# A change to a kernel

A Trainium2 kernel in raw Bass. Each change is traced through the code before it is run; then its result is given, and at the end why.

## The inputs

From the reference program:

~~~python
kernel_name = 'mk_sandwich_d1_jaxref_r8_49f40a'
~~~

The reference program's inputs, by name, type and shape:

~~~text
L0_attn_x: float32 [8, 512, 128]
L0_attn_w_qkv: float32 [128, 6144]
L0_attn_w_out: float32 [1024, 128]
L0_ffn_router_W: float32 [128, 15]
L0_ffn_router_b: float32 [15]
L0_ffn_sW1: float32 [128, 128]
L0_ffn_sb1: float32 [128]
L0_ffn_sW2: float32 [128, 128]
L0_ffn_sb2: float32 [128]
L0_ffn_eW1: float32 [15, 128, 128]
L0_ffn_eb1: float32 [15, 128]
L0_ffn_eW2: float32 [15, 128, 128]
L0_ffn_eb2: float32 [15, 128]
~~~

## The kernel

This version passes the check below. Parts that the changes do not touch are left out, as marked.

~~~python
import concourse.bass as bass
from concourse import mybir
from contextlib import ExitStack
P = 128
B, S, D = 8, 512, 128
H = 8
NT = S // P
E = 15
EA = E + 1
TOPK = 3
SCALE = float(D) ** -0.5
EPS = 1e-5
MASKED = -1e30
BIG = 3e38
F32 = mybir.dt.float32
F32R = mybir.dt.float32r
FFN_HEAD = 4
LOOP_HEAD = 6
P_GROUPS = [3], [2], [1, 0]
ROWS = [3, 2, 1, 0]
QKVS = dict(qu=0, ku=1, vu=2, q=3, k=4, v=5)
def castle_moe(nc, x, w_qkv, w_out, router_w, router_b, s_w1, s_b1, s_w2, s_b2, e_w1, e_b1, e_w2, e_b2, out):
    ALU, ACT, AX = mybir.AluOpType, mybir.ActivationFunctionType, mybir.AxisListType
    ctx = ExitStack()
    with ctx:
        def sb(name, shape, dt=F32):
            return ctx.enter_context(nc.sbuf_tensor(name, shape, dt))
        def sem(name):
            return ctx.enter_context(nc.semaphore(name))
# ... lines 30 to 41 left out
        SILU_ROW = (NT - 1) * P
        SILU_SIZE = (NT - 1) * S + P
# ... lines 44 to 63 left out
        rw, rb = sb("rw", [P, E]), sb("rb", [P, E])
# ... lines 65 to 76 left out
        y_t, y_hi, y_lo = sb("y_t", [P, S]), sb("y_hi", [P, S], F32R), sb("y_lo", [P, S], F32R)
# ... lines 78 to 82 left out
        bank = [ctx.enter_context(nc.psum_tensor(f"bank{n}", [P, 512], F32)) for n in range(8)]
        b_att, b_q, b_u, b_la = bank[0], bank[1], bank[2], bank[3]
        b_rows, b_pt = bank[4:6], bank[6:8]
        VALUES_V = [1, 3, 8, 9, 10, 11, 12, 13]
        VALUES_A = [0, 2, 4, 5, 6, 7, 14, 15]
        VALUE_BANK = [5, 4, 7, 5, 4, 7, 5, 4, 7, 4, 5, 0, 1, 7, 6, 0]
        YE_BANK = [bank[6], bank[7], bank[3], bank[1]]
        CW_BEFORE, BIAS_BEFORE = 3, 5
        b_cw = bank[2]
        def value_bank(k):
            return bank[VALUE_BANK[k]]
# ... lines 94 to 102 left out
        for n in QKVS:
            s["w_" + n] = sem("w_" + n)
        def p_blocks(dst, src, rows):
            at = 0
            for i in rows:
                n = min(i + 1, NT - 1)
                yield (dst[:, i * P:i * P + 9 * P].rearrange("p (j q) -> p j q", j=3)[:, 0:n, 0:P] if i <= 1 else
                       dst[:, P:10 * P].rearrange("p (j q) -> p j q", j=3)[:, 0:n, (i - 1) * P:i * P],
                       src[:, at:at + n * P].rearrange("p (j q) -> p j q", q=P))
                at += (i + 1) * P
        def p_bank(h, n):
            return (b_pt[0], b_pt[1], b_u if h >= H - 2 else b_q)[n]
        def normalise(dst, tiles, which=range(NT)):
            for t in which:
                last = nc.vector.tensor_scalar(dst[:, t, :], tiles[t], mv[:, t, 0:1], rstd[:, t:t + 1], ALU.subtract, ALU.mult)
            return last
# ... lines 119 to 126 left out
        PRODUCT_BANK = [2, 3, 0, 6, 7, 1]
# ... lines 128 to 130 left out
        def _(sp):
            for n in order[0:2] + ["vu"] + order[2:]:
                if n == order[1]:
                    sp.dma_start(x_in[:, :, :], xv[0]).then_inc(s["x_loaded"], 16)
                sp.dma_start(w_raw[n], w_qkv[:, QKVS[n] * 1024:(QKVS[n] + 1) * 1024]).then_inc(s["w_" + n], 16)
            sp.dma_start(wo_raw[:, :, :], w_out.rearrange("(h p) n -> p h n", p=P)).then_inc(s["w_loaded"], 16)
            sp.dma_start(w1_raw[:, 0:E, :], e_w1.rearrange("e d n -> d e n")).then_inc(s["ffn_loaded"], 16)
            sp.dma_start(w1_raw[:, E, :], s_w1).then_inc(s["ffn_loaded"], 16)
            sp.dma_start(w2[:, 0:E, :], e_w2.rearrange("e d n -> d e n")).then_inc(s["ffn_loaded"], 16)
            sp.dma_start(w2[:, E, :], s_w2).then_inc(s["ffn_loaded"], 16)
            sp.dma_start(b1_raw[0:E, :], e_b1).then_inc(s["ffn_loaded"], 16)
            sp.dma_start(b1_raw[E:EA, :], s_b1.rearrange("(a n) -> a n", a=1)).then_inc(s["ffn_loaded"], 16)
            sp.dma_start(b2[0:E, :], e_b2).then_inc(s["ffn_loaded"], 16)
            sp.dma_start(b2[E:EA, :], s_b2.rearrange("(a n) -> a n", a=1)).then_inc(s["ffn_loaded"], 16)
            sp.dma_start(rw[:, :], router_w).then_inc(s["ffn_loaded"], 16)
            sp.dma_start(rb[:, :], router_b.partition_broadcast(P)).then_inc(s["stored"], 16)
            def load_x(b):
                sp.wait_ge(s["xn_ready"], b)
                sp.dma_start(x_in[:, :, :], xv[b]).then_inc(s["x_loaded"], 16)
            def load_residual(b):
                sp.wait_ge(s["x1_ready"], b)
                sp.dma_start(x_res[:, :, :], xv[b]).then_inc(s["res_loaded"], 16)
            def store(b):
                sp.wait_ge(s["result_ready"], b + 1)
                sp.dma_start(ov[b], result[:, :, :]).then_inc(s["stored"], 16)
            load_x(1)
            sp.dma_start(x_res[:, :, :], xv[0]).then_inc(s["res_loaded"], 16)
            with sp.Fori(0, B - 2) as b:
                load_x(b + 2)
                load_residual(b + 1)
                store(b)
            load_residual(B - 1)
            store(B - 2)
            store(B - 1)
            sp.wait_ge(s["stored"], 16 * (B + 1))
        @block.gpsimd
        def _(pool):
# ... lines 168 to 174 left out
            g.memset(half_power[:, :], -0.5).then_inc(s["consts_made"], 1)
            g.memset(cw[:, :, E:EA], 1.0).then_inc(s["consts_made"], 1)
            pool.wait_ge(s["consts_made"], 5)
            g.affine_select(out=ident[:, :], in_=ident[:, :], compare_op=ALU.not_equal, fill=1.0, base=0,
# ... lines 179 to 183 left out
            def inv_sqrt(n):
                pool.wait_ge(s["var_ready"], n)
                g.tensor_tensor(rstd[:, :], var_eps[:, :], half_power[:, :], ALU.pow).then_inc(s["rstd_ready"], 1)
            def whole(dst, hi, lo):
                return g.tensor_tensor(dst, hi.bitcast(F32), lo.bitcast(F32), ALU.add)
            def whole_x(n):
                pool.wait_ge(s["xlo_made"], n)
                whole(xn_t[:, :], xn_hi[:, :], xn_lo[:, :]).then_inc(s["xt_moved"], 1)
            def whole_y(b):
                pool.wait_ge(s["ylo_made"], b + 1)
                whole(y_t[:, :], y_hi[:, :], y_lo[:, :]).then_inc(s["yt_moved"], 1)
            def finish(b):
                pool.wait_ge(s["stored"], 16 * b + 16)
                pool.wait_ge(s["normed_made"], 2 * b + 2)
                g.tensor_tensor(result[:, :, :], normed[:, :, :], x1[:, :, :], ALU.add).then_inc(s["result_ready"], 1)
            def add_attention(b):
                pool.wait_ge(s["res_loaded"], 16 * b + 16)
                pool.wait_ge(s["normed_made"], 2 * b + 1)
                g.tensor_tensor(x1[:, :, :], normed[:, :, :], x_res[:, :, :], ALU.add).then_inc(s["x1_ready"], 1)
            def mask_silu(h):
                pool.reg_add(silu_count, silu_count, 1)
                pool.wait_ge(s["consts_made"], 8)
                pool.wait_ge(s["silu_made"], silu_count)
                g.affine_select(out=diag[h % 2], in_=diag[h % 2], compare_op=ALU.is_ge, fill=MASKED, base=0,
                                pattern=[[0, NT], [-1, P]], channel_multiplier=1).then_inc(s["silu_masked"], 1)
            def head(b, h, masks=True, norm=None, routing=None):
                for n, i in enumerate(ROWS):
                    if n == 2 and routing is not None:
                        mask_ties(routing)
                    pool.reg_add(row_count, row_count, 1)
                    pool.wait_ge(s["consts_made"], 8)
                    pool.wait_ge(s["inv_made"], row_count)
                    g.tensor_scalar(probs[i], probs[i], row_inv[:, i:i + 1], 1.0,
                                    ALU.mult, ALU.mult).then_inc(s["row_normed"], 1)
                if norm is not None:
                    inv_sqrt(norm)
                if masks:
                    mask_silu(h + 1)
            def mask_ties(b):
                pool.wait_ge(s["ties_ready"], b + 1)
                pairs = [P, NT, E, E]
                g.tensor_tensor(tied[:, :, :, :], ties[:, :, :].unsqueeze(2).to_broadcast(pairs),
                                lower[:, :, :].unsqueeze(1).to_broadcast(pairs), ALU.mult).then_inc(s["ties_masked"], 1)
# ... lines 227 to 231 left out
            for h in range(LOOP_HEAD):
                head(0, h)
                if h < 2:
                    pool.wait_ge(s["w1_hi_made"], 1)
                    e = slice(h * EA // 2, (h + 1) * EA // 2)
                    g.tensor_tensor(w1_lo[:, e, :], w1_raw[:, e, :], w1_hi[:, e, :].bitcast(F32), ALU.subtract)\
                        .then_inc(s["w1_lo_made"], 1)
            with pool.Fori(0, B - 1) as b:
                for h in range(LOOP_HEAD, H):
                    head(b, h, masks=h < H - 1, norm=4 * b + 2 if h == H - 2 else None)
                whole_x(b + 2)
                inv_sqrt(4 * b + 3)
                mask_silu(0)
                add_attention(b)
                for h in range(LOOP_HEAD):
                    head(b + 1, h, norm={0: 4 * b + 4, FFN_HEAD: 4 * b + 5}.get(h), routing=b if h == 3 else None)
                    if h == 1:
                        whole_y(b)
                    if h == FFN_HEAD + 1:
                        finish(b)
            for h in range(LOOP_HEAD, H):
                head(B - 1, h, masks=h < H - 1)
            inv_sqrt(4 * B - 2)
            inv_sqrt(4 * B - 1)
            whole_y(B - 1)
            mask_ties(B - 1)
            inv_sqrt(4 * B)
        @block.tensor
        def _(pe):
            mm = nc.tensor.matmul
            def mm3(dst, a_hi, a_lo, c_hi, c_lo, start=True, stop=True, skip=False):
                mm(dst, a_lo, c_hi, start=start, stop=False, skip_group_check=skip)
                mm(dst, a_hi, c_lo, start=False, stop=False, skip_group_check=skip)
                return mm(dst, a_hi, c_hi, start=False, stop=stop, skip_group_check=skip)
            def tile(t):
                return slice(t * P, (t + 1) * P)
            def transpose_x():
                for t in range(NT):
                    last = nc.tensor.transpose(b_q[:, tile(t)], xn[:, t, :], ident[:, :])
                last.then_inc(s["xt_made"], 1)
            def value_group(k, b):
                before = [n for n in range(k) if VALUE_BANK[n] == VALUE_BANK[k]]
                if before:
                    wait_values(before[-1], b)
                elif VALUE_BANK[k] == 1:
                    pe.wait_ge(s["qlo_made"], H * b + 1)
                if k == 14:
                    pe.wait_ge(s["b1_moved"], 1)
                    if not isinstance(b, int):
                        pe.wait_ge(s["normed_made"], 2 * b - 1)
                hi, lo = ((wu_hi, wu_lo), (wv_hi, wv_lo))[k // 8]
                t, half = (k % 8) // 2, k % 2
                c = slice(half * 512, half * 512 + 512)
                mm3(value_bank(k)[:, :], xn_hi[:, tile(t)], xn_lo[:, tile(t)], hi[:, c], lo[:, c])\
                    .then_inc(s["val_made"], 1)
            def wait_values(k, b):
                if k in VALUES_V:
                    pe.wait_ge(s["val_moved_v"], len(VALUES_V) * b + VALUES_V.index(k) + 1)
                else:
                    pe.wait_ge(s["val_moved_a"], len(VALUES_A) * b + VALUES_A.index(k) + 1)
            def project_u(h):
                c = slice(h * D, (h + 1) * D)
                mm3(b_u[:, :], mu_hi[:, c], mu_lo[:, c], xn_hi[:, :], xn_lo[:, :]).then_inc(s["u_made"], 1)
            def project_q(h):
                c = slice(h * D, (h + 1) * D)
                mm3(b_q[:, :], mq_hi[:, c], mq_lo[:, c], xn_hi[:, :], xn_lo[:, :]).then_inc(s["q_made"], 1)
# ... lines 298 to 306 left out
            def lookahead_sum(h, g1):
                pe.wait_ge(s["la_made"], g1)
                for t in range(NT):
                    last = mm(b_la[:, tile(t)], la_t[:, t, :], vu[:, t, h * D:(h + 1) * D], start=True, stop=True)
                last.then_inc(s["su_made"], 1)
            def score_row(n):
                i = ROWS[n]
                w = (i + 1) * P
                mm3(b_rows[n % 2][:, 0:w], q_hi[:, tile(i)], q_lo[:, tile(i)], xn_hi[:, 0:w], xn_lo[:, 0:w])\
                    .then_inc(s["row_made"], 1)
            def transpose_rows(rows, dst, signal=True):
                at = 0
                for i in rows:
                    for j in range(i + 1):
                        last = nc.tensor.transpose(dst[:, at:at + P], probs[i][:, tile(j)], ident[:, :])
                        at += P
                last.then_inc(s["pt_made"], 1)
            def attend(h, j, first=False, end=False):
                c = slice(h * D, (h + 1) * D)
                if j == NT - 1:
                    return mm(b_att[:, j * P:S], vp_last[:, c], p_last[h % 2], start=first, stop=end, skip_group_check=True)
                at = slice(4 * j * P, (3 * j + NT) * P)
                return mm3(b_att[:, j * P:S], vp_hi[:, j, c], vp_lo[:, j, c], p_hi[h % 2][:, at], p_lo[h % 2][:, at],
                           start=first, stop=end, skip=True)
            def hidden_layer(e):
                mm3(b_rows[e % 2][:, :], w1_hi[:, e, :], w1_lo[:, e, :], y_hi[:, :], y_lo[:, :]).then_inc(s["hid_made"], 1)
            def output_layer(b, e):
                pe.wait_ge(s["hid_ready"], EA * b + e + 1)
                if e < 4 and not isinstance(b, int):
                    if e == 2:
                        pe.wait_ge(s["silu_made"], H * b + H + FFN_HEAD + 1)
                    else:
                        pe.wait_ge(s["pt_moved"], 3 * (H * b + H + FFN_HEAD) - {0: 2, 1: 1, 3: 0}[e])
                if e >= 4:
                    pe.wait_ge(s["ye_added"], EA * b + e - 3)
                for t in range(NT):
                    last = mm(YE_BANK[e % 4][:, tile(t)], hidden[e % 2][:, tile(t)], w2[:, e, :], start=True, stop=True)
                last.then_inc(s["ye_made"], 1)
            pe.wait_ge(s["consts_made"], 8)
            for k in range(10):
# ... lines 347 to 349 left out
                if k >= 4:
                    pe.wait_ge(s["wt_moved_a" if k % 2 == 0 else "wt_moved_v"], (k - 4) // 2 + 1)
                for n in range(4):
                    c = (half * 4 + n) * D
# ... lines 354 to 359 left out
            for name, left, right in products:
                moved = (left if right is None else right) + 1
                pe.wait_ge(s["wt_moved_a"], moved)
                pe.wait_ge(s["wt_moved_v"], moved)
                if right is None:
                    pe.wait_ge(s["w_loaded"], 16)
                    pe.wait_ge(s["xlo_made"], 1)
                for half in range(2):
                    for n in range(4):
                        h = half * 4 + n
                        rhs = wo_raw[:, h, :] if right is None else w_t[:, right, h * D:(h + 1) * D]
                        last = mm(bank[PRODUCT_BANK[k]][:, tile(n)], w_t[:, left, h * D:(h + 1) * D], rhs, start=True, stop=True)
                    last.then_inc(s["prod_made"], 1)
                    k += 1
            def head(b, h, finishing=None, finished=None):
                g0 = H * b + h
                pe.wait_ge(s["qlo_made"], g0 + 1)
                if h == 0:
                    wait_values(9, b)
                score_row(0)
                if h == 0:
                    wait_values(10, b)
                score_row(1)
                if finished is not None and h == FFN_HEAD:
                    pe.wait_ge(s["ye_added"], EA * finished + EA - 1)
                if h < H - 1:
                    lookahead_logits(g0 + 2)
                if h >= 2:
                    pe.wait_ge(s["pt_moved"], 3 * g0 - 1)
                    attend(h - 1, 2)
                    attend(h - 1, 3)
                if finishing is not None and h == 2:
                    router_logits(finishing)
                pe.wait_ge(s["row_maxed"], 4 * g0 + 1)
                score_row(2)
                pe.wait_ge(s["row_maxed"], 4 * g0 + 2)
                score_row(3)
                if h == 0:
                    value_group(14, b)
                    value_group(15, b)
                if h == 1:
                    wait_values(15, b)
                if h:
                    pe.wait_ge(s["pt_moved"], 3 * g0)
                    attend(h - 1, 0, first=h == 1)
                if h == H - 1 and not isinstance(b, int):
                    pe.wait_ge(s["xn_ready"], b + 2)
                    transpose_x()
                if finishing is not None and h == 1:
                    transpose_x1n(finishing, b_u)
                if h < H - 1:
                    lookahead_sum(h + 1, g0 + 2)
                    project_q(h + 1)
                if finishing is not None and h == 2:
                    pe.wait_ge(s["logits_moved"], finishing + 1)
                pe.wait_ge(s["row_normed"], 4 * g0 + 1)
                if h == 0:
# ... lines 417 to 423 left out
                transpose_rows(P_GROUPS[1], b_pt[1])
                if h < H - 2 and not (finishing is not None and h == 1):
                    project_u(h + 2)
                if h == 1:
                    attend(h - 1, 2)
                    attend(h - 1, 3)
                if finishing is not None and h == 1:
                    pe.wait_ge(s["ylo_made"], finishing + 1)
                    project_u(h + 2)
                if h < H - 2:
                    pe.wait_ge(s["qlo_made"], g0 + 2)
                pe.wait_ge(s["row_normed"], 4 * g0 + 4)
                transpose_rows(P_GROUPS[2], p_bank(h, 2))
            def transpose_x1n(b, dst):
                pe.wait_ge(s["x1n_ready"], b + 1)
                for t in range(NT):
                    last = nc.tensor.transpose(dst[:, tile(t)], x1n[:, t, :], ident[:, :])
                last.then_inc(s["yt_made"], 1)
            def router_logits(b):
                pe.wait_ge(s["yt_moved"], b + 1)
                for t in range(NT):
                    c = slice(t * 16, t * 16 + E)
                    last = mm(b_u[:, c], y_t[:, tile(t)], rw[:, :], start=True, stop=True)
                last.then_inc(s["logits_made"], 1)
            def transpose_gates(b):
                pe.wait_ge(s["cw_ready"], b + 1)
                if not isinstance(b, int):
                    pe.wait_ge(s["u_moved"], H * b + H + FFN_HEAD + 2)
                for t in range(NT):
                    last = nc.tensor.transpose(b_cw[0:EA, tile(t)], cw[:, t, :], ident[:, :])
                last.then_inc(s["cwt_made"], 1)
            def gated_biases(b):
                pe.wait_ge(s["cwt_moved"], b + 1)
                for t in range(NT):
                    last = mm(b_cw[:, tile(t)], cw_t[:, tile(t)], b2[:, :], start=True, stop=True)
                last.then_inc(s["bias_made"], 1)
            def experts(b):
                pe.wait_ge(s["w1_lo_made"], 2)
                pe.wait_ge(s["b1_moved"], 1)
                hidden_layer(0)
                hidden_layer(1)
                for e in range(EA):
                    if e == CW_BEFORE:
                        transpose_gates(b)
                    if e == BIAS_BEFORE:
                        gated_biases(b)
                    output_layer(b, e)
                    if e + 2 < EA:
                        hidden_layer(e + 2)
            def attend_last(b):
                pe.wait_ge(s["pt_moved"], 3 * (H * b + H) - 1)
                attend(H - 1, 2)
                attend(H - 1, 3)
                pe.wait_ge(s["pt_moved"], 3 * (H * b + H))
                attend(H - 1, 0)
                attend(H - 1, 1, end=True).then_inc(s["att_made"], 1)
            def attention_tokens(b):
                pe.wait_ge(s["att_moved"], b + 1)
                for t in range(NT):
                    last = nc.tensor.transpose(b_pt[0][:, tile(t)], att_t[:, tile(t)], ident[:, :])
                last.then_inc(s["atok_made"], 1)
            pe.wait_ge(s["splits_made"], 1)
# ... lines 486 to 496 left out
            wait_values(7, 0)
            lookahead_sum(0, 1)
            project_u(1)
            for k in range(12, 14):
                value_group(k, 0)
            pe.wait_ge(s["ffn_loaded"], 16 * 9)
            nc.tensor.transpose(b_pt[0][:, 0:EA], b1_raw[:, :], ident[0:EA, 0:EA]).then_inc(s["b1_made"], 1)
            for h in range(LOOP_HEAD):
                head(0, h)
            with pe.Fori(0, B - 1) as b:
                for h in range(LOOP_HEAD, H):
                    head(b, h)
                pe.wait_ge(s["xlo_made"], b + 2)
                value_group(0, b + 1)
                value_group(1, b + 1)
                pe.wait_ge(s["pt_moved"], 3 * (H * b + H) - 1)
                value_group(2, b + 1)
                value_group(3, b + 1)
                attend_last(b)
# ... lines 516 to 523 left out
                value_group(8, b + 1)
                wait_values(3, b + 1)
                wait_values(7, b + 1)
                lookahead_sum(0, H * b + H + 1)
                project_u(1)
                for k in range(9, 14):
                    value_group(k, b + 1)
                for h in range(FFN_HEAD):
                    head(b + 1, h, finishing=b)
                pe.wait_ge(s["qlo_made"], H * (b + 1) + FFN_HEAD + 1)
                experts(b)
                for h in range(FFN_HEAD, LOOP_HEAD):
                    head(b + 1, h, finished=b)
            for h in range(LOOP_HEAD, H):
                head(B - 1, h)
            attend_last(B - 1)
            attention_tokens(B - 1)
            transpose_x1n(B - 1, b_u)
            router_logits(B - 1)
            experts(B - 1)
        @block.scalar
        def _(act):
            a = nc.scalar.activation
            def move_x(n):
                act.wait_ge(s["xt_made"], n)
                a(xn_hi[:, :], b_q[:, :], ACT.Copy).then_inc(s["xhi_made"], 1)
            def move_values(k, made):
                act.wait_ge(s["val_made"], made)
                t, half = (k % 8) // 2, k % 2
                c = slice(half * 512, half * 512 + 512)
                if 8 <= k < 14:
                    a(vp_hi[:, t, c], value_bank(k)[:, :], ACT.Copy).then_inc(s["val_hi"], 1)
                else:
                    a(vu[:, t, c] if k < 8 else vp_last[:, c], value_bank(k)[:, :], ACT.Copy).then_inc(s["val_moved_a"], 1)
            def move_u(g1):
                act.wait_ge(s["u_made"], g1)
                a(qu_t[:, :], b_u[:, :], ACT.Copy).then_inc(s["u_moved"], 1)
            def q_high(g1):
                act.wait_ge(s["q_made"], g1)
                a(q_hi[:, :], b_q[:, :], ACT.Copy).then_inc(s["qhi_made"], 1)
            def tanh_logits(g1):
                act.wait_ge(s["quku_made"], g1)
                a(b_la[:, :], b_la[:, :], ACT.Tanh, scale=0.5).then_inc(s["tanh_la"], 1)
            def tanh_sums(g1):
                act.wait_ge(s["su_made"], g1)
                a(tanh_su[:, :, :], b_la[:, :].rearrange("p (t q) -> p t q", t=NT), ACT.Tanh, scale=-1.0)\
                    .then_inc(s["tanh_made"], 1)
            act.wait_ge(s["w_vu"], 16)
            a(wu_hi[:, :], w_raw["vu"], ACT.Copy).then_inc(s["wu_hi_made"], 1)
            for k in range(0, 10, 2):
                act.wait_ge(s["wt_made"], k + 1)
                a(w_t[:, k // 2, 0:512], bank[4 + k % 4][:, :], ACT.Copy).then_inc(s["wt_moved_a"], 1)
                if k == 2:
                    move_x(1)
            for k in range(6):
                act.wait_ge(s["prod_made"], k + 1)
                hi = prod_dst[products[k // 2][0]][0]
                a(hi[:, (k % 2) * 512:(k % 2) * 512 + 512], bank[PRODUCT_BANK[k]][:, :], ACT.Copy,
                  scale=1.0 if k >= 4 else SCALE).then_inc(s["prod_hi"], 1)
            def head(b, h, finishing=None):
                g0 = H * b + h
                for n, i in enumerate(ROWS):
                    act.wait_ge(s["row_maxed"], 4 * g0 + n + 1)
                    a(probs[i], probs[i], ACT.Exp, bias=neg_max[:, i:i + 1], scale=-1.0,
                      accum_out=row_sum[:, i:i + 1]).then_inc(s["row_exped"], 1)
                    if n == 0 and h < H - 1:
                        tanh_logits(g0 + 2)
                    if n == 1 and h == 0:
                        move_values(14, 16 * b + 15)
                if finishing is not None and h == 1:
                    move_x1n(finishing, b_u)
                if h < H - 1:
                    tanh_sums(g0 + 2)
                    q_high(g0 + 2)
                    if h == 0:
                        move_values(15, 16 * b + 16)
                elif not isinstance(b, int):
                    move_x(b + 2)
                if finishing is not None and h == 2:
                    exp_gates(finishing)
                for n, rows in enumerate(P_GROUPS):
                    if n == 2 and h < H - 2:
                        move_u(g0 + 3)
                    act.wait_ge(s["pt_made"], 3 * g0 + n + 1)
                    if 3 in rows:
                        a(p_last[h % 2], b_pt[0][:, 3 * P:4 * P], ACT.Copy)
                    for dst, src in p_blocks(p_hi[h % 2], p_bank(h, n), rows):
                        last = a(dst, src, ACT.Copy)
                    last.then_inc(s["pt_hi"], 1)
            def move_x1n(b, src):
                act.wait_ge(s["yt_made"], b + 1)
                a(y_hi[:, :], src[:, :], ACT.Copy).then_inc(s["yhi_made"], 1)
            def exp_gates(b):
                act.wait_ge(s["logits_shifted"], b + 1)
                a(gates[:, :, :], logits[:, :, :], ACT.Exp).then_inc(s["gates_exped"], 1)
            def relu(b, e):
                act.wait_ge(s["hid_made"], EA * b + e + 1)
                a(hidden[e % 2][:, :], b_rows[e % 2][:, :], ACT.Relu, bias=b1[:, e:e + 1]).then_inc(s["hid_ready"], 1)
            def experts(b):
                for e in range(EA):
                    if e == CW_BEFORE + 2:
                        act.wait_ge(s["cwt_made"], b + 1)
                        a(cw_t[:, :], b_cw[0:EA, :], ACT.Copy).then_inc(s["cwt_moved"], 1)
                    relu(b, e)
            for k in (0, 2, 4, 5, 6, 7):
                move_values(k, k + 1)
            move_u(1)
            q_high(1)
            tanh_logits(1)
# ... lines 633 to 636 left out
            for k in range(12, 14):
                move_values(k, k + 1)
            act.wait_ge(s["b1_made"], 1)
            a(b1[:, :], b_pt[0][:, 0:EA], ACT.Copy).then_inc(s["b1_moved"], 1)
            a(w1_hi[:, :, :], w1_raw[:, :, :], ACT.Copy).then_inc(s["w1_hi_made"], 1)
            for h in range(LOOP_HEAD):
                head(0, h)
            with act.Fori(0, B - 1) as b:
                for h in range(LOOP_HEAD, H):
                    head(b, h)
# ... lines 647 to 658 left out
                for k in range(9, 14):
                    move_values(k, v0 + k)
                for h in range(FFN_HEAD):
                    head(b + 1, h, finishing=b)
                experts(b)
                for h in range(FFN_HEAD, LOOP_HEAD):
                    head(b + 1, h)
            for h in range(LOOP_HEAD, H):
                head(B - 1, h)
            move_x1n(B - 1, b_u)
            exp_gates(B - 1)
            experts(B - 1)
        @block.vector
        def _(dve):
            v = nc.vector
            norm_count, row_count = dve.alloc_register("norm_count"), dve.alloc_register("row_count")
            step_count, logit_count = dve.alloc_register("step_count"), dve.alloc_register("logit_count")
            dve.reg_mov(step_count, 0)
            dve.reg_mov(logit_count, 0)
            dve.reg_mov(norm_count, 0)
            dve.reg_mov(row_count, 0)
            def norm_stats(tiles, which=range(NT)):
                for t in which:
                    last = v.bn_stats(stats[:, t, :], tiles[t])
                if t == NT - 1:
                    last.then_inc(s["stats_made"], 1)
            def norm_aggregate():
                dve.reg_add(norm_count, norm_count, 1)
                dve.wait_ge(s["consts_made"], 8)
                dve.wait_ge(s["stats_made"], norm_count)
                for t in range(NT):
                    last = v.bn_aggr(mv[:, t, :], stats[:, t, :])
                last.then_inc(s["mv_made"], 1)
                dve.wait_ge(s["mv_made"], norm_count)
                v.tensor_scalar(var_eps[:, :], mv[:, :, 1], EPS, None, ALU.add).then_inc(s["var_ready"], 1)
            def low_part(dst, src, hi):
                return v.tensor_tensor(dst, src, hi.bitcast(F32), ALU.subtract)
            def x_low(n):
                dve.wait_ge(s["xhi_made"], n)
                low_part(xn_lo[:, :], b_q[:, :], xn_hi[:, :]).then_inc(s["xlo_made"], 1)
            def move_values(k, made):
                dve.wait_ge(s["val_made"], made)
                v.tensor_copy(vu[:, k // 2, 512:1024], value_bank(k)[:, :]).then_inc(s["val_moved_v"], 1)
            def value_low(k, b):
                dve.wait_ge(s["val_hi"], 6 * b + k - 7)
                t, half = (k % 8) // 2, k % 2
                c = slice(half * 512, half * 512 + 512)
                low_part(vp_lo[:, t, c], value_bank(k)[:, :], vp_hi[:, t, c]).then_inc(s["val_moved_v"], 1)
            def p_low(h, n, made):
                dve.wait_ge(s["pt_hi"], made)
                rows = P_GROUPS[n]
                for (dst, src), (hi, _) in zip(p_blocks(p_lo[h % 2], p_bank(h, n), rows), p_blocks(p_hi[h % 2], p_bank(h, n), rows)):
                    last = low_part(dst, src, hi)
                last.then_inc(s["pt_moved"], 1)
            def q_low(g1):
                dve.wait_ge(s["qhi_made"], g1)
                low_part(q_lo[:, :], b_q[:, :], q_hi[:, :]).then_inc(s["qlo_made"], 1)
            def lookahead(g1):
                dve.wait_ge(s["tanh_la"], g1)
                v.scalar_tensor_tensor(la_t[:, :, :], b_la[:, :].rearrange("p (t q) -> p t q", t=NT), 1.0,
                                       quarter[:, :, :], ALU.add, ALU.mult).then_inc(s["la_made"], 1)
            def silu(g1, h):
                dve.wait_ge(s["silu_zeroed"], 1)
                dve.wait_ge(s["tanh_made"], g1)
                v.scalar_tensor_tensor(diag[h % 2], tanh_su[:, :, :], 1.0, b_la[:, :].rearrange("p (t q) -> p t q", t=NT),
                                       ALU.subtract, ALU.mult).then_inc(s["silu_made"], 1)
# ... lines 725 to 737 left out
            for k in range(6):
                dve.wait_ge(s["prod_hi"], k + 1)
                hi, lo = prod_dst[products[k // 2][0]]
                c = slice((k % 2) * 512, (k % 2) * 512 + 512)
                v.scalar_tensor_tensor(lo[:, c], bank[PRODUCT_BANK[k]][:, :], 1.0 if k >= 4 else SCALE,
                                       hi[:, c].bitcast(F32), ALU.mult, ALU.subtract).then_inc(s["prod_lo"], 1)
            def max_row(n, h):
                i = ROWS[n]
                w = (i + 1) * P
                dve.reg_add(row_count, row_count, 1)
                dve.wait_ge(s["consts_made"], 8)
                dve.wait_ge(s["row_made"], row_count)
                v.tensor_tensor_reduce(out=probs[i], in0=b_rows[n % 2][:, 0:w], in1=neg_silu[h % 2][i],
                                       scale=-1.0, scalar=BIG, op0=ALU.add, op1=ALU.min,
                                       accum_out=neg_max[:, i:i + 1]).then_inc(s["row_maxed"], 1)
            def invert_sum(n, g0):
                i = ROWS[n]
                dve.wait_ge(s["row_exped"], 4 * g0 + n + 1)
                v.reciprocal(row_inv[:, i:i + 1], row_sum[:, i:i + 1]).then_inc(s["inv_made"], 1)
            def head(b, h, finishing=None, finished=None):
                g0 = H * b + h
                routing = h if finishing is not None else None
                dve.wait_ge(s["silu_masked"], g0 + 1)
                max_row(0, h)
                if routing == 3:
                    largest_gates()
                max_row(1, h)
                if routing == 3:
                    compare_gates()
                if h == 0:
                    value_low(13, b)
                if h not in (0, FFN_HEAD) or (h and isinstance(b, int)):
                    p_low(h - 1, 2, 3 * g0)
                if routing == 3:
                    count_above()
                invert_sum(0, g0)
                stat_tiles, norm, ended = None, None, None
                if finishing is not None and h == 0:
                    dve.wait_ge(s["x1_ready"], finishing + 1)
                    stat_tiles, norm = x1_tiles, (x1n, x1_tiles, 4 * finishing + 4)
                if finishing is not None and h == 1:
                    ended = x1n, x1_tiles, s["x1n_ready"]
                if finished is not None and h == FFN_HEAD:
                    stat_tiles, norm = ffn_tiles, (normed, ffn_tiles, 4 * finished + 5)
                if finished is not None and h == FFN_HEAD + 1:
                    ended = normed, ffn_tiles, s["normed_made"]
                if h == H - 2 and not isinstance(b, int):
                    dve.wait_ge(s["x_loaded"], 16 * b + 32)
                    stat_tiles, norm = x_tiles, (xn, x_tiles, 4 * b + 2)
                if h == H - 1 and not isinstance(b, int):
                    ended = xn, x_tiles, s["xn_ready"]
                if stat_tiles and h != FFN_HEAD:
                    norm_stats(stat_tiles, (0, 1))
                if ended and h != FFN_HEAD + 1:
                    normalise(ended[0], ended[1], (2, 3)).then_inc(ended[2], 1)
                if h < H - 1:
                    lookahead(g0 + 2)
                invert_sum(1, g0)
                max_row(2, h)
                if routing == 2:
                    add_router_bias(finishing)
                max_row(3, h)
                if ended and h == FFN_HEAD + 1:
                    normalise(ended[0], ended[1], (2, 3)).then_inc(ended[2], 1)
                if routing == 2:
                    max_logit()
                if stat_tiles:
                    norm_stats(stat_tiles, range(4) if h == FFN_HEAD else (2, 3))
                invert_sum(2, g0)
                if routing == 2:
                    shift_logits()
                invert_sum(3, g0)
                if stat_tiles:
                    norm_aggregate()
                if finishing is not None and h == 1:
                    x1n_low(finishing, b_u)
                if h < H - 1:
                    silu(g0 + 2, h + 1)
                    q_low(g0 + 2)
                elif not isinstance(b, int):
                    x_low(b + 2)
                if routing == 2:
# ... lines 820 to 832 left out
                if norm:
                    dve.wait_ge(s["rstd_ready"], norm[2])
                    normalise(norm[0], norm[1], (0, 1))
                if h == H - 1 or (h == FFN_HEAD - 1 and not isinstance(b, int)):
                    p_low(h, 2, 3 * g0 + 3)
                if routing == 3:
                    choose_experts()
            def x1n_low(b, src):
                dve.wait_ge(s["yhi_made"], b + 1)
                low_part(y_lo[:, :], src[:, :], y_hi[:, :]).then_inc(s["ylo_made"], 1)
            wide, pairs = [P, NT, E], [P, NT, E, E]
            def step(ins):
                ins.then_inc(s["route_step"], 1)
                dve.reg_add(step_count, step_count, 1)
            def wait_step():
                dve.wait_ge(s["consts_made"], 8)
                dve.wait_ge(s["route_step"], step_count)
            def add_router_bias(b):
                dve.wait_ge(s["stored"], 16)
                dve.wait_ge(s["logits_made"], b + 1)
                raw = b_u[:, 0:NT * 16].rearrange("p (t e) -> p t e", t=NT)[:, :, 0:E]
                v.tensor_tensor(logits[:, :, :], raw, rb[:, :].unsqueeze(1).to_broadcast(wide), ALU.add)\
                    .then_inc(s["logits_moved"], 1)
                dve.reg_add(logit_count, logit_count, 1)
            def max_logit():
                dve.wait_ge(s["consts_made"], 8)
                dve.wait_ge(s["logits_moved"], logit_count)
                step(v.tensor_reduce(top[:, :], logits[:, :, :], AX.X, ALU.max))
            def shift_logits():
                wait_step()
                v.tensor_tensor(logits[:, :, :], logits[:, :, :], top[:, :].unsqueeze(2).to_broadcast(wide), ALU.subtract)\
                    .then_inc(s["logits_shifted"], 1)
            def sum_gates(b):
                dve.wait_ge(s["gates_exped"], b + 1)
                step(v.tensor_reduce(route_sum[:, :], gates[:, :, :], AX.X, ALU.add))
            def invert_gate_sum():
                wait_step()
                step(v.reciprocal(route_inv[:, :], route_sum[:, :]))
            def scale_gates():
                wait_step()
                step(v.tensor_tensor(gates[:, :, :], gates[:, :, :], route_inv[:, :].unsqueeze(2).to_broadcast(wide), ALU.mult))
            def largest_gates():
                wait_step()
                for t in range(NT):
                    last = v.max(top8[:, t, :], gates[:, t, :])
                step(last)
            def compare_gates():
                kth = top8[:, :, TOPK - 1:TOPK].to_broadcast(wide)
                wait_step()
                v.tensor_tensor(above[:, :, :], gates[:, :, :], kth, ALU.is_gt)
                step(v.tensor_tensor(ties[:, :, :], gates[:, :, :], kth, ALU.is_equal))
            def count_above():
                wait_step()
                v.tensor_reduce(n_above[:, :], above[:, :, :], AX.X, ALU.add).then_inc(s["ties_ready"], 1)
            def rank_ties(b):
                dve.wait_ge(s["ties_masked"], b + 1)
                step(v.tensor_reduce(rank[:, :, :], tied[:, :, :, :], AX.X, ALU.add))
            def rank_all():
                wait_step()
                step(v.tensor_tensor(rank[:, :, :], rank[:, :, :], n_above[:, :].unsqueeze(2).to_broadcast(wide), ALU.add))
            def keep_first_ties():
                wait_step()
                step(v.scalar_tensor_tensor(ties[:, :, :], rank[:, :, :], float(TOPK), ties[:, :, :], ALU.is_lt, ALU.mult))
            def choose_experts():
                wait_step()
                step(v.tensor_tensor(ties[:, :, :], ties[:, :, :], above[:, :, :], ALU.add))
                wait_step()
                v.tensor_tensor(cw[:, :, 0:E], ties[:, :, :], gates[:, :, :], ALU.mult).then_inc(s["cw_ready"], 1)
            def experts(b):
                dve.wait_ge(s["cw_ready"], b + 1)
                for e in range(EA):
                    if e == BIAS_BEFORE:
                        dve.wait_ge(s["ye_added"], EA * b + e)
                        dve.wait_ge(s["bias_made"], b + 1)
                        v.tensor_tensor(ffn[:, :, :], b_cw[:, :].rearrange("p (t n) -> p t n", t=NT), ffn[:, :, :], ALU.add)\
                            .then_inc(s["bias_added"], 1)
                        dve.wait_ge(s["bias_added"], b + 1)
                    elif e:
                        dve.wait_ge(s["ye_added"], EA * b + e)
                    dve.wait_ge(s["ye_made"], EA * b + e + 1)
                    for t in range(NT):
                        made, weight = YE_BANK[e % 4][:, t * P:(t + 1) * P], cw[:, t, e:e + 1]
                        if e == 0:
                            last = v.tensor_scalar(ffn[:, t, :], made, weight, None, ALU.mult)
                        else:
                            last = v.scalar_tensor_tensor(ffn[:, t, :], made, weight, ffn[:, t, :], ALU.mult, ALU.add)
                    last.then_inc(s["ye_added"], 1)
                dve.wait_ge(s["ye_added"], EA * b + EA)
            def move_attention(b):
                dve.wait_ge(s["att_made"], b + 1)
                v.tensor_copy(att_t[:, :], b_att[:, :]).then_inc(s["att_moved"], 1)
            def norm_attention(b, n):
                dve.wait_ge(s["rstd_ready"], n)
                normalise(normed, att_tiles).then_inc(s["normed_made"], 1)
            for k in (1, 3):
                move_values(k, k + 1)
            q_low(1)
# ... lines 930 to 937 left out
            with dve.Fori(0, B - 1) as b:
# ... lines 939 to 954 left out
                for h in range(FFN_HEAD):
                    head(b + 1, h, finishing=b)
                experts(b)
                for h in range(FFN_HEAD, LOOP_HEAD):
                    head(b + 1, h, finished=b)
            for h in range(LOOP_HEAD, H):
                head(B - 1, h)
            last_b = B - 1
            move_attention(last_b)
            dve.wait_ge(s["atok_made"], last_b + 1)
            norm_stats(att_tiles)
            norm_aggregate()
            norm_attention(last_b, 4 * last_b + 2)
            dve.wait_ge(s["res_loaded"], 16 * last_b + 16)
            dve.wait_ge(s["normed_made"], 2 * last_b + 1)
            v.tensor_tensor(x1[:, :, :], normed[:, :, :], x_res[:, :, :], ALU.add).then_inc(s["x1_ready"], 1)
            dve.wait_ge(s["x1_ready"], last_b + 1)
            norm_stats(x1_tiles)
            norm_aggregate()
            dve.wait_ge(s["rstd_ready"], 4 * last_b + 3)
            normalise(x1n, x1_tiles).then_inc(s["x1n_ready"], 1)
            x1n_low(last_b, b_u)
            add_router_bias(last_b)
            max_logit()
            shift_logits()
            sum_gates(last_b)
            invert_gate_sum()
            scale_gates()
            largest_gates()
            compare_gates()
            count_above()
            rank_ties(last_b)
            rank_all()
            keep_first_ties()
            choose_experts()
            experts(last_b)
            norm_stats(ffn_tiles)
            norm_aggregate()
            dve.wait_ge(s["rstd_ready"], 4 * last_b + 4)
            normalise(normed, ffn_tiles).then_inc(s["normed_made"], 1)
            dve.wait_ge(s["stored"], 16 * last_b + 16)
            dve.wait_ge(s["normed_made"], 2 * last_b + 2)
            v.tensor_tensor(result[:, :, :], normed[:, :, :], x1[:, :, :], ALU.add).then_inc(s["result_ready"], 1)
_INS = ["x", "w_qkv", "w_out", "router_W", "router_b", "sW1", "sb1", "sW2", "sb2", "eW1", "eb1", "eW2", "eb2"]
def kernel(**inputs):
    import numpy as np
# ... lines 1001 to 1004 left out
    for n in _INS:
        a = np.ascontiguousarray(inputs[("L0_attn_" if n in _INS[:3] else "L0_ffn_") + n])
        arrays[f"in_{n}"] = a
        args.append(nc.dram_tensor(f"in_{n}", a.shape, F32, kind="ExternalInput").ap())
    args.append(nc.dram_tensor("out", (B, S, D), F32, kind="ExternalOutput").ap())
# ... lines 1010 to 1012 left out
~~~

## The check

Each version is built for the chip and then run in the instruction-level simulator with its race detector on. The run must end, and the outputs must be finite and agree with the reference within bounds. A version can fail by a data race, a semaphore race, a deadlock, NaN or inf, wrong values, a read of memory that it has not written, or a refusal by the build. The simulator fills memory that was never written with NaN and refuses most reads of bytes that still belong to an earlier tile. The race detector takes semaphore waits and drains, with what follows from them, as order. Queue order serves between TensorE's matmuls and transposes, except in the row-tile case below; on another engine it does not order a compute instruction's write after an earlier compute instruction's read, whatever the distance. It also counts as data races, when nothing orders them, two engines on one PSUM bank and 32-partition quadrant, reads included; two matmuls from different row tiles of one tiling mode into one bank and quadrant; and two Pool instructions in which different Q7 cores both read or both write the same 16 partitions, the cores being counted from each operand's start partition. A wait on an engine's compute instruction covers its earlier compute instructions. Most reads of SBUF or PSUM bytes last written under another tensor's name are refused, padding included.

## Change 1, to the kernel above

~~~diff
--- before.py
+++ after.py
@@ -253,7 +253,6 @@
                 head(B - 1, h, masks=h < H - 1)
             inv_sqrt(4 * B - 2)
             inv_sqrt(4 * B - 1)
-            whole_y(B - 1)
             mask_ties(B - 1)
             inv_sqrt(4 * B)
         @block.tensor
@@ -373,10 +372,11 @@
                     k += 1
             def head(b, h, finishing=None, finished=None):
                 g0 = H * b + h
-                pe.wait_ge(s["qlo_made"], g0 + 1)
-                if h == 0:
-                    wait_values(9, b)
-                score_row(0)
+                if not (finished is not None and h == FFN_HEAD):
+                    pe.wait_ge(s["qlo_made"], g0 + 1)
+                    if h == 0:
+                        wait_values(9, b)
+                    score_row(0)
                 if h == 0:
                     wait_values(10, b)
                 score_row(1)
@@ -389,7 +389,7 @@
                     attend(h - 1, 2)
                     attend(h - 1, 3)
                 if finishing is not None and h == 2:
-                    router_logits(finishing)
+                    router_logits(finishing, b_u)
                 pe.wait_ge(s["row_maxed"], 4 * g0 + 1)
                 score_row(2)
                 pe.wait_ge(s["row_maxed"], 4 * g0 + 2)
@@ -432,6 +432,8 @@
                     project_u(h + 2)
                 if h < H - 2:
                     pe.wait_ge(s["qlo_made"], g0 + 2)
+                if finishing is not None and h == FFN_HEAD - 1:
+                    hidden_layer(0)
                 pe.wait_ge(s["row_normed"], 4 * g0 + 4)
                 transpose_rows(P_GROUPS[2], p_bank(h, 2))
             def transpose_x1n(b, dst):
@@ -439,11 +441,11 @@
                 for t in range(NT):
                     last = nc.tensor.transpose(dst[:, tile(t)], x1n[:, t, :], ident[:, :])
                 last.then_inc(s["yt_made"], 1)
-            def router_logits(b):
+            def router_logits(b, dst):
                 pe.wait_ge(s["yt_moved"], b + 1)
                 for t in range(NT):
                     c = slice(t * 16, t * 16 + E)
-                    last = mm(b_u[:, c], y_t[:, tile(t)], rw[:, :], start=True, stop=True)
+                    last = mm(dst[:, c], y_t[:, tile(t)], rw[:, :], start=True, stop=True)
                 last.then_inc(s["logits_made"], 1)
             def transpose_gates(b):
                 pe.wait_ge(s["cw_ready"], b + 1)
@@ -458,15 +460,18 @@
                     last = mm(b_cw[:, tile(t)], cw_t[:, tile(t)], b2[:, :], start=True, stop=True)
                 last.then_inc(s["bias_made"], 1)
             def experts(b):
-                pe.wait_ge(s["w1_lo_made"], 2)
-                pe.wait_ge(s["b1_moved"], 1)
-                hidden_layer(0)
+                if isinstance(b, int):
+                    pe.wait_ge(s["ylo_made"], b + 1)
+                    hidden_layer(0)
                 hidden_layer(1)
                 for e in range(EA):
                     if e == CW_BEFORE:
                         transpose_gates(b)
                     if e == BIAS_BEFORE:
                         gated_biases(b)
+                    if e == EA - 1 and not isinstance(b, int):
+                        pe.wait_ge(s["qlo_made"], H * b + H + FFN_HEAD + 1)
+                        score_row(0)
                     output_layer(b, e)
                     if e + 2 < EA:
                         hidden_layer(e + 2)
@@ -503,6 +508,8 @@
             nc.tensor.transpose(b_pt[0][:, 0:EA], b1_raw[:, :], ident[0:EA, 0:EA]).then_inc(s["b1_made"], 1)
             for h in range(LOOP_HEAD):
                 head(0, h)
+            pe.wait_ge(s["w1_lo_made"], 2)
+            pe.wait_ge(s["b1_moved"], 1)
             with pe.Fori(0, B - 1) as b:
                 for h in range(LOOP_HEAD, H):
                     head(b, h)
@@ -530,7 +537,6 @@
                     value_group(k, b + 1)
                 for h in range(FFN_HEAD):
                     head(b + 1, h, finishing=b)
-                pe.wait_ge(s["qlo_made"], H * (b + 1) + FFN_HEAD + 1)
                 experts(b)
                 for h in range(FFN_HEAD, LOOP_HEAD):
                     head(b + 1, h, finished=b)
@@ -539,7 +545,7 @@
             attend_last(B - 1)
             attention_tokens(B - 1)
             transpose_x1n(B - 1, b_u)
-            router_logits(B - 1)
+            router_logits(B - 1, b_att)
             experts(B - 1)
         @block.scalar
         def _(act):
@@ -604,6 +610,8 @@
                 for n, rows in enumerate(P_GROUPS):
                     if n == 2 and h < H - 2:
                         move_u(g0 + 3)
+                    if n == 2 and finishing is not None and h == FFN_HEAD - 1:
+                        relu(finishing, 0)
                     act.wait_ge(s["pt_made"], 3 * g0 + n + 1)
                     if 3 in rows:
                         a(p_last[h % 2], b_pt[0][:, 3 * P:4 * P], ACT.Copy)
@@ -620,7 +628,7 @@
                 act.wait_ge(s["hid_made"], EA * b + e + 1)
                 a(hidden[e % 2][:, :], b_rows[e % 2][:, :], ACT.Relu, bias=b1[:, e:e + 1]).then_inc(s["hid_ready"], 1)
             def experts(b):
-                for e in range(EA):
+                for e in range(0 if isinstance(b, int) else 1, EA):
                     if e == CW_BEFORE + 2:
                         act.wait_ge(s["cwt_made"], b + 1)
                         a(cw_t[:, :], b_cw[0:EA, :], ACT.Copy).then_inc(s["cwt_moved"], 1)
@@ -665,6 +673,8 @@
                     head(b + 1, h)
             for h in range(LOOP_HEAD, H):
                 head(B - 1, h)
+            act.wait_ge(s["yt_made"], B)
+            a(y_t[:, :], b_u[:, :], ACT.Copy).then_inc(s["yt_moved"], 1)
             move_x1n(B - 1, b_u)
             exp_gates(B - 1)
             experts(B - 1)
@@ -757,8 +767,9 @@
             def head(b, h, finishing=None, finished=None):
                 g0 = H * b + h
                 routing = h if finishing is not None else None
-                dve.wait_ge(s["silu_masked"], g0 + 1)
-                max_row(0, h)
+                if not (finished is not None and h == FFN_HEAD):
+                    dve.wait_ge(s["silu_masked"], g0 + 1)
+                    max_row(0, h)
                 if routing == 3:
                     largest_gates()
                 max_row(1, h)
@@ -778,6 +789,7 @@
                 if finishing is not None and h == 1:
                     ended = x1n, x1_tiles, s["x1n_ready"]
                 if finished is not None and h == FFN_HEAD:
+                    dve.wait_ge(s["ye_added"], EA * finished + EA)
                     stat_tiles, norm = ffn_tiles, (normed, ffn_tiles, 4 * finished + 5)
                 if finished is not None and h == FFN_HEAD + 1:
                     ended = normed, ffn_tiles, s["normed_made"]
@@ -795,7 +807,7 @@
                 invert_sum(1, g0)
                 max_row(2, h)
                 if routing == 2:
-                    add_router_bias(finishing)
+                    add_router_bias(finishing, b_u)
                 max_row(3, h)
                 if ended and h == FFN_HEAD + 1:
                     normalise(ended[0], ended[1], (2, 3)).then_inc(ended[2], 1)
@@ -847,10 +859,10 @@
             def wait_step():
                 dve.wait_ge(s["consts_made"], 8)
                 dve.wait_ge(s["route_step"], step_count)
-            def add_router_bias(b):
+            def add_router_bias(b, src):
                 dve.wait_ge(s["stored"], 16)
                 dve.wait_ge(s["logits_made"], b + 1)
-                raw = b_u[:, 0:NT * 16].rearrange("p (t e) -> p t e", t=NT)[:, :, 0:E]
+                raw = src[:, 0:NT * 16].rearrange("p (t e) -> p t e", t=NT)[:, :, 0:E]
                 v.tensor_tensor(logits[:, :, :], raw, rb[:, :].unsqueeze(1).to_broadcast(wide), ALU.add)\
                     .then_inc(s["logits_moved"], 1)
                 dve.reg_add(logit_count, logit_count, 1)
@@ -909,6 +921,9 @@
                         dve.wait_ge(s["bias_added"], b + 1)
                     elif e:
                         dve.wait_ge(s["ye_added"], EA * b + e)
+                    if e == EA - 1 and not isinstance(b, int):
+                        dve.wait_ge(s["silu_masked"], H * b + H + FFN_HEAD + 1)
+                        max_row(0, FFN_HEAD)
                     dve.wait_ge(s["ye_made"], EA * b + e + 1)
                     for t in range(NT):
                         made, weight = YE_BANK[e % 4][:, t * P:(t + 1) * P], cw[:, t, e:e + 1]
@@ -917,7 +932,6 @@
                         else:
                             last = v.scalar_tensor_tensor(ffn[:, t, :], made, weight, ffn[:, t, :], ALU.mult, ALU.add)
                     last.then_inc(s["ye_added"], 1)
-                dve.wait_ge(s["ye_added"], EA * b + EA)
             def move_attention(b):
                 dve.wait_ge(s["att_made"], b + 1)
                 v.tensor_copy(att_t[:, :], b_att[:, :]).then_inc(s["att_moved"], 1)
@@ -974,7 +988,7 @@
             dve.wait_ge(s["rstd_ready"], 4 * last_b + 3)
             normalise(x1n, x1_tiles).then_inc(s["x1n_ready"], 1)
             x1n_low(last_b, b_u)
-            add_router_bias(last_b)
+            add_router_bias(last_b, b_att)
             max_logit()
             shift_logits()
             sum_gates(last_b)
@@ -988,6 +1002,7 @@
             keep_first_ties()
             choose_experts()
             experts(last_b)
+            dve.wait_ge(s["ye_added"], EA * B)
             norm_stats(ffn_tiles)
             norm_aggregate()
             dve.wait_ge(s["rstd_ready"], 4 * last_b + 4)
~~~

### Trace

1. Hunks in order.
 - Pool tail: `whole_y(B - 1)` removed (`y_t`, `yt_moved`, wait on `ylo_made`).
 - PE `head`: the `qlo_made` wait and `score_row(0)` are skipped when `finished` is given and h is 4. `router_logits` takes a destination. `hidden_layer(0)` (bank 4) is added in finishing head 3.
 - PE `experts`: the int case waits `ylo_made`. The loop case starts at `hidden_layer(1)` and issues `score_row(0)` before output 15. Waits on `w1_lo_made` and `b1_moved` move before the loop, and the separate `qlo_made` wait goes.
 - PE tail: the last router logits go to `b_att` (bank 0).
 - ACT: `relu(finishing, 0)` is added in head 3, the loop `experts` starts at e=1, and the tail copies `b_u` to `y_t` with `yt_moved`.
 - DVE: `max_row(0, FFN_HEAD)` moves into `experts` at e=15. The final `ye_added` wait moves to head 4 and to the tail. `add_router_bias` takes a source.

2. The early hidden layer: does it overwrite scores still being read in bank 4? In head 3, rows n=0 and n=2 use bank 4, and n=1 and n=3 use bank 5. Just before the new call PE waits `qlo_made >= g0 + 2`. On DVE `q_low(g0 + 2)` follows `max_row(3, h)`, and a wait covers earlier work of that engine, so both banks have been read. With b=0, g0=11 and the wait is 13, equal to the removed `H * (b + 1) + FFN_HEAD + 1` = 13. With b=6, both are 61. `hidden_layer(1)` on bank 5 is covered by the same wait.

3. Operands of that call: `y_hi` and `y_lo` are ready by `pe.wait_ge(s["ylo_made"], finishing + 1)` in head 1. `w1_lo` and `w1_hi` are covered by `w1_lo_made >= 2`, now before the loop. Pool makes those increments after its heads 0 and 1, once `w1_hi_made` has come from ACT ahead of ACT's heads, so the wait can be met. All writers are the same as before.

4. ACT `relu(finishing, 0)` sits at n == 2 of head 3, before `pt_made >= 3*g0 + 3`. Can it stall the group it precedes? PE issues `project_u(5)`, then `hidden_layer(0)`, then group 2's transposes. ACT does `move_u`, relu, then waits for group 2. PE's `qlo_made` wait needs DVE `q_low`, which needs ACT `q_high`, earlier in ACT's head 3. The orders agree, with no cycle.

5. The buffer written: `hidden[0]` was last read by output 14 of the previous batch. The `hid_made` increment of the new layer comes later on PE, and the Trainium skill's TensorE page says matmuls start and complete in program order, so `act.wait_ge(s["hid_made"], EA * b + e + 1)` orders the write behind that read. Counts: batch 0 gives 1 from head 3, then 2 to 16; batch 1 gives 17. ACT consumes them in that order. The definition of `hidden` is left out; no statement is made about it beyond its use here. Bank 4's next writer, `hidden_layer(2)`, follows output 0's `hid_ready >= EA*b + 1`.

6. The early `score_row(0)` at e=15: is bank 4 free? Hidden 14 lies in bank 4 and hidden 15 in bank 5. Output 14 waited `hid_ready >= EA*b + 15`, the increment of relu 14. So bank 4 is free, while relu 15 may still read bank 5, a different bank. The q operands are guarded by `qlo_made >= H*b + H + 5`, which is g0 + 1 for head 4.

7. DVE's matching `max_row(0, 4)`: `row_count` advances after head 3's row 3 and before head 4's row 1, the order in which PE raises `row_made`. `silu_masked >= H*b + H + 5` is the skipped head's g0 + 1, and `neg_silu[0]` is right for h = 4. It writes `probs[3]` and `neg_max[:, 3:4]`. Head 3's transposes of `probs[3]` precede `row_made` in PE order; the ACT exponent finished before Pool's normalisation, which those transposes waited for. No old reader remains.

8. Deadlock at e=15: DVE waits `ye_added` 15 of the batch, its own, then `row_made`. PE's score needs only output 14, whose `ye_added` requirement is 11. DVE then waits `ye_made` 16; PE's output 15 waits `hid_ready` 16 and `ye_added` 12. Pool's mask for head 4 is issued in its head 3 and depends on DVE's head 3 only. Everything advances.

9. Head 4 after the skip: `score_row(1)` goes to bank 5, released by output 15's `hid_ready >= EA*b + 16`. `score_row(2)` into bank 4 still waits `row_maxed >= 4*g0 + 1`. The `ye_added` 15 wait protects bank 3 for the lookahead. Bank 1, holding output 15, must be read before `project_q(5)`: `lookahead_sum` first waits `la_made`, and DVE issues that lookahead after its e=15 accumulation and after a wait on `ye_added` 16. Closed by that chain. The body of `lookahead_logits` is left out and is not altered.

10. The moved `ye_added` wait: between `experts` and it, DVE runs `max_row(1)` and `invert_sum(0)`, neither touching `ffn`. `norm_stats(ffn_tiles, range(4))` follows it. In the tail `EA * B` = 128 equals `EA*7 + 16`, ahead of its `norm_stats`. The next write of `cw` also comes after.

11. The tail's `y_t`: does ACT collide with Pool or PE? ACT waits `yt_made >= 8`. PE earlier waited `yt_moved >= 7`, met only by Pool's last `whole_y`, and read `y_t` in `router_logits(B - 2)` before the eighth transpose. So the old write and read are both ordered, and ACT's increment can only be the eighth. Wait 8 needs seven from Pool and one from ACT, leaving no ambiguous increment. Pool's remaining instructions do not use `y_t`, and `y_t` is F32 with 512 columns, like bank 2.

12. Bank 2 there: ACT reads it twice, then DVE `x1n_low` waits `yhi_made`, covering both. PE, released by `yt_moved`, writes logits to bank 0 instead, so it does not meet those readers. Bank 0's attention was read by `move_attention`, and PE waited `att_moved` in `attention_tokens`. `add_router_bias` reads bank 0 after `logits_made`, only the 15 written columns of each 16. With Pool's removed `ylo_made` dependency gone, PE gets an explicit `ylo_made >= 8` before its hidden layer. The later gate transposes on bank 2 wait `cw_ready`, behind all of these reads.

13. Tail Pool work: `mask_ties` and `inv_sqrt(4 * B)` keep their own waits, and the removed call fed only `yt_moved`. Output banks 6, 7, 3 and 1 were last read by DVE before `x1n_ready` or by ACT before its `yt_moved`. Nothing is left open.

14. Weighing: no printed line shows a missing order, a miscounted wait or a cycle. The riskiest access is the early `score_row(0)` into bank 4 with its moved `max_row`, closed by output 14's `hid_ready` wait and the unchanged `row_count` order. The forecast is a pass, with residual risk in the lines left out.

Verdict before the run: it passes the check (chance of passing: 88 in 100).

### Result

The version passed the check.

## Why change 1 passed

A near version failed with a data race:

~~~text
PsumBankConflict: PSUM bank conflict (core 0): PE WRITE(bank2) and the earlier Activation READ(bank2) both use PSUM bank 2, partitions 0-31, and nothing orders them: the earlier instruction is Activation instruction #1101 and engine PE is only synchronized with Activation instructions through #1100.
Prior Instruction I-2991 : ACT Activation wait:S[yt_made]>=8 out=[dt.float32r@y_hi_set:[[512, 128], [1, 512]]] in=[dt.float32@bank2_set:[[512, 128], [1, 512]], 0, 1, 0] func=ActivationFunctionType.Copy  update:S[yhi_made]++1
[cut]
~~~

From that version to this one (the hunks that bear on the fault; 4 others are left out):

~~~diff
--- before.py
+++ after.py
@@ -390,5 +390,5 @@
                     attend(h - 1, 3)
                 if finishing is not None and h == 2:
-                    router_logits(finishing)
+                    router_logits(finishing, b_u)
                 pe.wait_ge(s["row_maxed"], 4 * g0 + 1)
                 score_row(2)
@@ -442,9 +442,9 @@
                     last = nc.tensor.transpose(dst[:, tile(t)], x1n[:, t, :], ident[:, :])
                 last.then_inc(s["yt_made"], 1)
-            def router_logits(b):
+            def router_logits(b, dst):
                 pe.wait_ge(s["yt_moved"], b + 1)
                 for t in range(NT):
                     c = slice(t * 16, t * 16 + E)
-                    last = mm(b_u[:, c], y_t[:, tile(t)], rw[:, :], start=True, stop=True)
+                    last = mm(dst[:, c], y_t[:, tile(t)], rw[:, :], start=True, stop=True)
                 last.then_inc(s["logits_made"], 1)
             def transpose_gates(b):
@@ -545,5 +546,5 @@
             attention_tokens(B - 1)
             transpose_x1n(B - 1, b_u)
-            router_logits(B - 1)
+            router_logits(B - 1, b_att)
             experts(B - 1)
         @block.scalar
@@ -806,5 +808,5 @@
                 max_row(2, h)
                 if routing == 2:
-                    add_router_bias(finishing)
+                    add_router_bias(finishing, b_u)
                 max_row(3, h)
                 if ended and h == FFN_HEAD + 1:
@@ -858,8 +860,8 @@
                 dve.wait_ge(s["consts_made"], 8)
                 dve.wait_ge(s["route_step"], step_count)
-            def add_router_bias(b):
+            def add_router_bias(b, src):
                 dve.wait_ge(s["stored"], 16)
                 dve.wait_ge(s["logits_made"], b + 1)
-                raw = b_u[:, 0:NT * 16].rearrange("p (t e) -> p t e", t=NT)[:, :, 0:E]
+                raw = src[:, 0:NT * 16].rearrange("p (t e) -> p t e", t=NT)[:, :, 0:E]
                 v.tensor_tensor(logits[:, :, :], raw, rb[:, :].unsqueeze(1).to_broadcast(wide), ALU.add)\
                     .then_inc(s["logits_moved"], 1)
@@ -988,5 +989,5 @@
             normalise(x1n, x1_tiles).then_inc(s["x1n_ready"], 1)
             x1n_low(last_b, b_u)
-            add_router_bias(last_b)
+            add_router_bias(last_b, b_att)
             max_logit()
             shift_logits()
~~~

The weak point is the tail, where `whole_y(B - 1)` is removed from Pool. That call waited on `ylo_made`. DVE `x1n_low` raises it after waiting on `yhi_made`, so the eighth `yt_moved` followed both split reads of bank 2.

Now ACT raises `yt_moved` straight after copying `b_u` to `y_t`. `move_x1n(B - 1, b_u)` comes after that increment. A PE write to bank 2 released by `yt_moved` is therefore unordered with it.

The near version made that write with `mm(b_u[:, c], ...)`. Its message names the PE write and Activation #1101, whose `yt_made` wait and `yhi_made` update identify `move_x1n`, and says PE is synchronized only through #1100, likely the copy. The deciding rule is stated in the message, and the PSUM page also forbids two engines on one bank and quadrant, reads included.

This version calls `router_logits(B - 1, b_att)` and `add_router_bias(last_b, b_att)`, so the logits use bank 0. Its attention was read by `move_attention`, and `attention_tokens` has already waited on `att_moved`. In the loop `b_u` stays; there Pool's `whole_y(b)` still waits on `ylo_made`, and so does PE itself in head 1, before `project_u(h + 2)`. The next PE write to bank 2, the gate transposes, waits on `cw_ready`, which DVE raises after `x1n_low`.

On a chip. No chip run of this version is shown, and a pass in the simulator leaves that open.

The trace in hindsight. The forecast was right, and step 12 decided it: ACT and DVE may still read bank 2, so here the released logits go to bank 0. Steps 11 and 12 together cover the replaced Pool call, although the last step named the early `score_row(0)` as riskiest. Recounted: `qlo_made` 13 and 61, `ye_added` 128, seven Pool increments of `yt_moved` plus one from ACT. Steps 5 and 9 say that `hidden` and `lookahead_logits` are left out. The pass settles, for the simulator, the early `hidden_layer(0)`, the moved `max_row(0, FFN_HEAD)` and the tail's bank 0 logits.

To carry over. When a semaphore's increment moves to another engine, list every read that the old increment followed. Where a later read of the same PSUM bank and quadrant is no longer covered, check that the released PE write goes to another bank or quadrant or has another wait that covers that read.
